# A change to a kernel

A Trainium2 kernel in raw Bass. Each change is traced through the code before it is run; then its result is given, and at the end why.

## The inputs

From the reference program:

~~~python
kernel_name = 'mk_flamingo_gated_d1_seqx_r8_3669c9'
~~~

The reference program's inputs, by name, type and shape:

~~~text
x: float32 [32, 128, 128]
ctx_1024: float32 [32, 120, 128]
mask_SxS2_ik0: int32 [128, 120]
g_xattn: float32 [1]
g_ffn: float32 [1]
L0_xattn_Wq: float32 [128, 128]
L0_xattn_bq: float32 [128]
L0_xattn_Wk: float32 [128, 128]
L0_xattn_bk: float32 [128]
L0_xattn_Wv: float32 [128, 128]
L0_xattn_bv: float32 [128]
L0_xattn_Wo: float32 [128, 128]
L0_xattn_bo: float32 [128]
L0_ffn_gate_w: float32 [128, 8]
L0_ffn_gate_b: float32 [8]
L0_ffn_w1: float32 [8, 128, 512]
L0_ffn_b1: float32 [8, 512]
L0_ffn_w2: float32 [8, 512, 128]
L0_ffn_b2: float32 [8, 128]
~~~

## The kernel

This version passes the check below. Parts that the changes do not touch are left out, as marked.

~~~python
from contextlib import ExitStack
import concourse.bass as bass
from concourse import mybir
F32 = mybir.dt.float32
F32R = mybir.dt.float32r
I32 = mybir.dt.int32
U32 = mybir.dt.uint32
ALU = mybir.AluOpType
ACT = mybir.ActivationFunctionType
AX_X = mybir.AxisListType.X
B, LQ, D = 32, 128, 128
LK = 120
NH, DK = 16, 8
NE, FF = 8, 512
NC = FF // 128
GB = 4
NG = B // GB
HG = 4
NHG = NH // HG
NP = GB * NHG
TOK = GB * LQ
KEYS = GB * LK
EPS = 1e-5
MASKED = -1e30
NS = NP // 2
EXTRAS = {0: ("Z",), 1: ("C", "OT"), 2: ("PROJ", "K"), 3: ("Q",), 4: ("V",), 5: ("Z2",), 6: ("GATE",), 7: ("RANK", "TOT")}
NEXT = ("Z", "C", "K", "Q", "V")
SB = (4, 4)
NB = len(SB)
SB0 = [sum(SB[:b]) for b in range(NB)]
TS = 256
TH = TS // 128
NTB = [(2 * n * TOK + NE * (TS - 1)) // TS for n in SB]
N0 = [sum(NTB[:b]) for b in range(NB)]
NTM = max(NTB)
CAP = max(SB) * TOK
ROWS = NE * CAP + NE * TS
W_B1 = FF + NC * D
W_B2 = W_B1 + NC
WROW = W_B2 + D
NW = 4
ROUTE_1, ROUTE = 4, 17
R_COUNT = 10
NTAB, TAB_AT = 17, 11
NYG = 8
ZROW = 8 * D
SUBS = [4 * (n + 1) for n in NTB]
SUB_FIRST = NS * (SB[0] + 1) + 2
SUB_RATE = 3
DRAIN = NS * NG + NS
def sb_of(F):
    return max(b for b in range(NB) if SB0[b] <= F)
def slot_subs(t):
    if t < SUB_FIRST:
        return []
    return list(range(min((t - SUB_FIRST) * SUB_RATE, SUBS[0]), min((t - SUB_FIRST + 1) * SUB_RATE, SUBS[0])))
def slot_entries(G, s):
    names = []
    for name in EXTRAS.get(s, ()):
        if name in NEXT:
            if G + 1 < NG:
                names.append((name, G + 1))
        elif name == "TOT":
            if G >= 1 and G in [SB0[b] + SB[b] for b in range(NB)]:
                names.append((name, G - 1))
        elif G >= 1:
            names.append((name, G - 1))
    return names
def slot_units(t):
    if t + 1 >= NS * NG:
        return []
    return [2 * (t + 1), 2 * (t + 1) + 1]
def ring_order():
    order = [(name, 0) for name in NEXT] + [("S", 0), ("S", 1)]
    for G in range(NG + 1):
        for s in range(NS):
            order += [("S", n) for n in slot_units(NS * G + s)]
            order += slot_entries(G, s)
    return {key: k for k, key in enumerate(order)}
RING = ring_order()
NA = 4
def at(group, per_group, k):
    return group * per_group + k
def wait(eng, sem, value):
    if value > 0:
        eng.wait_ge(sem, value)
def build(nc, x, ctx, mask, g_x, g_f, wq, bq, wk, bk, wv, bv, wo, bo, gate_w, gate_b, w1, b1, w2, b2,
          ident, sel, iota, hmask, out):
    with ExitStack() as es:
        def sb(name, shape, dt=F32):
            return es.enter_context(nc.sbuf_tensor(name, shape, dt))
        def ps(name):
            return es.enter_context(nc.psum_tensor(name, [128, 512], F32))
        def sem(name):
            return es.enter_context(nc.semaphore(name))
        zs = [nc.dram_tensor(f"zs{b}", [ROWS, D], F32, kind="Internal").ap() for b in range(NB)]
        ys = [nc.dram_tensor(f"ys{b}", [NTB[b] * TS, D], F32, kind="Internal").ap() for b in range(NB)]
        wpk = nc.dram_tensor("wpk", [NE, 128, WROW], F32, kind="Internal").ap()
        b2d = nc.dram_tensor("b2d", [NE, D], F32, kind="Internal").ap()
        X = sb("X", [128, B, D])
        ctx_sb = sb("ctx_sb", [LK, B, D])
        I = sb("I", [128, 128])
# ... lines 103 to 114 left out
        hm = sb("hm", [128, HG])
# ... lines 116 to 123 left out
        wq_sb = sb("wq_sb", [128, NHG, 32])
        wk_sb = sb("wk_sb", [128, NHG, 32])
        bq_raw = sb("bq_raw", [128, NHG])
        bk_raw = sb("bk_raw", [128, NHG])
        bqn = sb("bqn", [128, 1])
        bkn = sb("bkn", [128, 1])
        bkm = sb("bkm", [128, HG])
        wv_sb = sb("wv_sb", [128, D])
        bv_sb = sb("bv_sb", [128, 1])
        bvb = sb("bvb", [128, 128])
        wo_sb = sb("wo_sb", [128, D])
        bo_sb = sb("bo_sb", [128, D])
        wg_sb = sb("wg_sb", [128, NE])
# ... lines 137 to 147 left out
        z1 = sb("z1", [128, GB, D])
        z2 = sb("z2", [128, 2, GB, D])
        z1T = sb("z1T", [128, TOK])
        cT = sb("cT", [128, KEYS])
        Q = sb("Q", [128, 2, TOK])
        Kb = sb("Kb", [128, 2, HG, KEYS])
        V1 = sb("V1", [LK, 2, GB * NH, DK + 1])
        nmax = sb("nmax", [128, 4, HG])
        P = sb("P", [128, 4, HG, LK])
        PT = sb("PT", [LK, 2, HG * LQ])
        orec = sb("orec", [128, NH])
        On = sb("On", [128, GB, D])
        OT = sb("OT", [128, TOK])
        xb = sb("xb", [128, GB, D])
        z2T = sb("z2T", [128, TOK])
        gs = sb("gs", [128, GB, NE])
        top = sb("top", [128, GB, 8])
        idx = sb("idx", [128, GB, 8], U32)
# ... lines 166 to 173 left out
        CU = sb("CU", [128, B + NB, NE], F32R)
# ... lines 175 to 198 left out
        H = sb("H", [128, 2, NC, TS])
# ... lines 200 to 202 left out
        A = [ps(f"A{r}") for r in range(NA)]
        Tb = ps("T")
        Ob = ps("O")
# ... lines 206 to 216 left out
        prep_dve = sem("prep_dve")
        prep_pool = sem("prep_pool")
        tanh_done = sem("tanh_done")
        const_done = sem("const_done")
        bvo_ready = sem("bvo_ready")
        a_ready = sem("a_ready")
# ... lines 223 to 225 left out
        z1_done = sem("z1_done")
        max_done = sem("max_done")
        t_ready = sem("t_ready")
        pt_act = sem("pt_act")
        pt_dve = sem("pt_dve")
        pv_done = sem("pv_done")
        o_free = sem("o_free")
        orec_done = sem("orec_done")
        xb_done = sem("xb_done")
        ln2_step = sem("ln2_step")
        rstd2_done = sem("rstd2_done")
        z2_done = sem("z2_done")
        b2p_ready = sem("b2p_ready")
# ... lines 239 to 255 left out
        N_FIRST = 16 * 8
        N_CONST = 16 * 10
        N_WPK = 16 * (NE + 3)
        X_PARTS = ((GB, 2 * GB), (2 * GB, B))
        C_PARTS = ((0, GB), (GB, 2 * GB), (2 * GB, B))
        def group_x(G):
            return X[:, G * GB:(G + 1) * GB, :]
        def batch_x(G, i):
            return X[:, G * GB + i, :]
        def bank(*key):
            return A[RING[key] % NA]
        def ready(eng, *key):
            eng.wait_ge(a_ready, RING[key] + 1)
        def freed(eng, *key):
            eng.wait_ge(a_free[RING[key] % NA], RING[key] // NA + 1)
        def free_sem(*key):
            return a_free[RING[key] % NA]
        def copied(eng, n):
            if n >= 0:
                eng.wait_ge(pt_dve if n % 2 else pt_act, n // 2 + 1)
        def stores_before(b, i, r):
            return sum(1 for n in range(N0[b] + i) if n % 2 == r)
        def gathers_before(b):
            return 2 * GB * SB0[b]
# ... lines 280 to 326 left out
            def store(b, i):
                n = N0[b] + i
                sp.wait_ge(yo_done, n + 1)
                sp.dma_start(ys[b][i * TS:(i + 1) * TS].rearrange("(h p) d -> p h d", p=128),
                             yo[:, n % 2, :, :]).then_inc(y_out[n % 2], 16)
            def result(G):
                sp.wait_ge(comb_done, 2 * GB * (G + 1))
                sp.dma_start(out[G * GB:(G + 1) * GB].rearrange("b q d -> q b d"), group_x(G)).then_inc(out_done, 16)
# ... lines 335 to 348 left out
        def _(pe):
            mm = nc.tensor.matmul
            def entry(*key):
                k = RING[key]
                wait(pe, a_free[k % NA], k // NA)
                return A[k % NA]
            def z_entry(G):
                a = entry("Z", G)
                pe.wait_ge(z1_done, G + 1)
                for i in range(GB):
                    last = nc.tensor.transpose(a[:, i * LQ:(i + 1) * LQ], z1[:, i, :], I[:])
                last.then_inc(a_ready, 1)
            def c_entry(G):
                a = entry("C", G)
                pe.wait_ge(in_ctx[min(G, 2)], 16)
                for i in range(GB):
                    last = nc.tensor.transpose(a[:, i * LK:(i + 1) * LK], ctx_sb[:, G * GB + i, :], I[0:LK, 0:LK])
                last.then_inc(a_ready, 1)
            def k_entry(G):
                a = entry("K", G)
                freed(pe, "C", G)
                mm(a[:, 0:KEYS], wk_sb[:].rearrange("p g r -> p (g r)"), cT[:], start=True, stop=True).then_inc(a_ready, 1)
            def q_entry(G):
                a = entry("Q", G)
                freed(pe, "Z", G)
                mm(a[:], wq_sb[:].rearrange("p g r -> p (g r)"), z1T[:], start=True, stop=True).then_inc(a_ready, 1)
            def v_entry(G):
                a = entry("V", G)
                freed(pe, "C", G)
                for i in range(GB):
                    last = mm(a[0:LK, i * D:(i + 1) * D], cT[:, i * LK:(i + 1) * LK], wv_sb[:], start=True, stop=True)
                last.then_inc(a_ready, 1)
            def scores(n):
                G, u = divmod(n, NP)
                i, g = divmod(u, NHG)
                a = entry("S", n)
                if u == 0:
                    freed(pe, "Q", G)
                    freed(pe, "K", G)
                r = slice(32 * g, 32 * g + 32)
                mm(a[:, 0:HG * LK].rearrange("p (j k) -> p j k", j=HG), Q[r, G % 2, i * LQ:(i + 1) * LQ],
                   Kb[r, G % 2, :, i * LK:(i + 1) * LK], start=True, stop=False, tile_position=(32 * g, 0))
            def add_mask(n):
                mm(bank("S", n)[:, 0:HG * LK].rearrange("p (j k) -> p j k", j=HG), I_r[:],
                   mb_r[:].unsqueeze(1).broadcast_to((128, HG, LK)), start=False, stop=True).then_inc(a_ready, 1)
            def transposes(n):
                freed(pe, "S", n)
                copied(pe, n - 1)
                for j in range(HG):
                    last = nc.tensor.transpose(Tb[0:LK, j * LQ:(j + 1) * LQ], P[:, n % 4, j, :], I[:])
                last.then_inc(t_ready, 1)
            def values(n):
                G, u = divmod(n, NP)
                i, g = divmod(u, NHG)
                copied(pe, n)
                if u == 0:
                    freed(pe, "V", G)
                if g == 0:
                    pe.wait_ge(o_free, n // NHG + 1)
                for j in range(HG):
                    h = j * NHG + g
                    last = mm(Ob[:, h * (DK + 1):(h + 1) * (DK + 1)], PT[:, n % 2, j * LQ:(j + 1) * LQ],
                              V1[:, G % 2, i * NH + h, :], start=True, stop=True)
                last.then_inc(pv_done, 1)
            def ot_entry(G):
                a = entry("OT", G)
                pe.wait_ge(o_free, at(G, GB, GB) + 1)
                for i in range(GB):
                    last = nc.tensor.transpose(a[:, i * LQ:(i + 1) * LQ], On[:, i, :], I[:])
                last.then_inc(a_ready, 1)
            def proj_entry(G):
                a = entry("PROJ", G)
                freed(pe, "OT", G)
                for i in range(GB):
                    last = mm(a[:, i * D:(i + 1) * D], OT[:, i * LQ:(i + 1) * LQ], wo_sb[:], start=True, stop=True)
                last.then_inc(a_ready, 1)
            def z2_entry(F):
                a = entry("Z2", F)
                pe.wait_ge(z2_done, F + 1)
                for i in range(GB):
                    last = nc.tensor.transpose(a[:, i * LQ:(i + 1) * LQ], z2[:, F % 2, i, :], I[:])
                last.then_inc(a_ready, 1)
            def gate_entry(F):
                a = entry("GATE", F)
                freed(pe, "Z2", F)
                for i in range(GB):
                    last = mm(a[:, i * NE:(i + 1) * NE], z2T[:, i * LQ:(i + 1) * LQ], wg_sb[:], start=True, stop=True)
                last.then_inc(a_ready, 1)
            def rank_entry(F):
                a, c0 = entry("RANK", F), F * GB + sb_of(F)
                pe.wait_ge(route_step, at(F, ROUTE, R_COUNT))
                mm(a[:, 0:GB * NE], tri[:], Mh[:].rearrange("p i e -> p (i e)"), start=True, stop=False)
                mm(a[:, 0:GB * NE], ones[:], CU[:, c0:c0 + GB, :].rearrange("p i e -> p (i e)"), start=False,
                   stop=True).then_inc(a_ready, 1)
            def total_entry(F):
                a = entry("TOT", F)
                mm(a[:, 0:NE], ones[:], CU[:, F * GB + sb_of(F) + GB, :], start=True, stop=True).then_inc(a_ready, 1)
            entries = {"Z": z_entry, "C": c_entry, "K": k_entry, "Q": q_entry, "V": v_entry, "OT": ot_entry, "PROJ": proj_entry,
                       "Z2": z2_entry, "GATE": gate_entry, "RANK": rank_entry, "TOT": total_entry}
            def u_bank(b, half):
                return Ub if b < NB - 1 or half == 0 else Tb
            def tile_transposes(b, i):
                n = N0[b] + i
                pe.wait_ge(z_in[n % NW], 16 * (n // NW + 1))
                wait(pe, yo_done, N0[b] + max(i - 2, 0))
                wait(pe, zt_done, n)
                for h in range(TH):
                    last = nc.tensor.transpose(Yb[:, (TH + h) * 128:(TH + h + 1) * 128], zin[:, n % NW, h, :], I[:])
                last.then_inc(zt_ready, 1)
            def first_product(b, i, half):
                n = N0[b] + i
# ... lines 460 to 462 left out
                if b < NB - 1 or (i == 0 and half == 0):
                    wait(pe, h_done, NC * n + 2 * half)
                elif i == 0:
                    copied(pe, NG * NP - 2)
                    copied(pe, NG * NP - 1)
                else:
                    wait(pe, h_done, NC * n - 2 + 2 * half)
                for c in (2 * half, 2 * half + 1):
                    last = mm(u_bank(b, half)[:, (c % 2) * TS:(c % 2 + 1) * TS], wbuf[:, n % NW, c * 128:(c + 1) * 128],
                              zT[:, n % 2, :], start=True, stop=True)
                last.then_inc(u_ready, 1)
            def second_product(b, i, h):
                n = N0[b] + i
                if h == 0:
                    pe.wait_ge(h_done, NC * (n + 1))
                    pe.wait_ge(zt_done, N0[b] + min(i + 3, NTB[b]))
                    wait(pe, yo_done, n)
                for c in range(NC):
                    last = mm(Yb[:, h * 128:(h + 1) * 128], H[:, n % 2, c, h * 128:(h + 1) * 128],
                              wbuf[:, n % NW, FF + c * D:FF + (c + 1) * D], start=(c == 0), stop=(c == NC - 1))
                if h == TH - 1:
                    last.then_inc(y_ready, 1)
            def sub(b, k):
                i, q = divmod(k, 4)
                if q < 2:
                    if q == 1 and i + 1 < NTB[b]:
                        tile_transposes(b, i + 1)
                    if i < NTB[b]:
                        first_product(b, i, q)
                elif i >= 1:
                    second_product(b, i - 1, q - 2)
            def slot(G, s):
                t = NS * G + s
                ks = slot_subs(t)
                done = NG * NP
                if 0 <= 2 * t - 2 < done:
                    transposes(2 * t - 2)
                if 0 <= 2 * t - 3 < done:
                    values(2 * t - 3)
                for k in ks[0:1]:
                    sub(0, k)
                for n in slot_units(t):
                    scores(n)
                for n in slot_units(t):
                    add_mask(n)
                for k in ks[1:2]:
                    sub(0, k)
                for name, g in slot_entries(G, s):
                    entries[name](g)
                for k in ks[2:3]:
                    sub(0, k)
                if 0 <= 2 * t - 1 < done:
                    transposes(2 * t - 1)
                if 0 <= 2 * t - 2 < done:
                    values(2 * t - 2)
                for k in ks[3:]:
                    sub(0, k)
                if t + 1 == SUB_FIRST:
                    tile_transposes(0, 0)
            pe.wait_ge(in_first, N_FIRST)
            z_entry(0)
            c_entry(0)
            pe.wait_ge(prep_dve, 4)
            k_entry(0)
            q_entry(0)
            v_entry(0)
            pe.wait_ge(in_const, N_CONST)
            nc.tensor.transpose(Tb[0:NE, 0:D], b2_sb[:], I[:]).then_inc(b2p_ready, 1)
            pe.wait_ge(prep_dve, 14)
            mm(Ob[:, 0:D], bvb[:], wo_sb[:], start=True, stop=True).then_inc(bvo_ready, 1)
            for n in range(2):
                scores(n)
            for n in range(2):
                add_mask(n)
            pe.wait_ge(prep_dve, 16)
            pe.wait_ge(b2t_done, 1)
            for G in range(NG + 1):
                for s in range(NS):
                    slot(G, s)
            for k in range(min((DRAIN - SUB_FIRST) * SUB_RATE, SUBS[0]), SUBS[0]):
                sub(0, k)
# ... lines 544 to 548 left out
        def _(act):
            def exps(n):
                act.wait_ge(max_done, n + 1)
                wait(act, t_ready, n - 3)
                a = bank("S", n)
                for j in range(HG):
                    ins = nc.scalar.activation(P[:, n % 4, j, :], a[:, j * LK:(j + 1) * LK], ACT.Exp,
                                               bias=nmax[:, n % 4, j:j + 1], scale=mtmp[:, 3:4])
                ins.then_inc(free_sem("S", n), 1)
            def copy_pt(n):
                act.wait_ge(t_ready, n + 1)
                wait(act, pv_done, n - 1)
                nc.scalar.copy(PT[:, n % 2, :], Tb[0:LK, :]).then_inc(pt_act, 1)
            def evict(name, G):
                key = (name, G)
                a = bank(*key)
                if name == "Z":
                    ready(act, *key)
                    nc.scalar.copy(z1T[:], a[:]).then_inc(free_sem(*key), 1)
                elif name == "C":
                    ready(act, *key)
                    nc.scalar.copy(cT[:], a[:, 0:KEYS]).then_inc(free_sem(*key), 1)
                elif name == "K":
                    ready(act, *key)
                    for j in range(HG):
                        ins = nc.scalar.activation(Kb[:, G % 2, j, :], a[:, 0:KEYS], ACT.Identity,
                                                   bias=bkm[:, j:j + 1], scale=hm[:, j:j + 1])
                    ins.then_inc(free_sem(*key), 1)
                elif name == "Q":
                    ready(act, *key)
                    nc.scalar.activation(Q[:, G % 2, :], a[:], ACT.Identity, bias=bqn[:, 0:1]).then_inc(free_sem(*key), 1)
                elif name == "OT":
                    ready(act, *key)
                    nc.scalar.copy(OT[:], a[:]).then_inc(free_sem(*key), 1)
                elif name == "Z2":
                    ready(act, *key)
                    nc.scalar.copy(z2T[:], a[:]).then_inc(free_sem(*key), 1)
            def hidden(b, i, half):
                n = N0[b] + i
                act.wait_ge(u_ready, 2 * n + half + 1)
                wait(act, y_ready, n - 1)
                u = Ub if b < NB - 1 or half == 0 else Tb
                for c in (2 * half, 2 * half + 1):
                    nc.scalar.activation(H[:, n % 2, c, :], u[:, (c % 2) * TS:(c % 2 + 1) * TS], ACT.Relu,
                                         bias=wbuf[:, n % NW, W_B1 + c:W_B1 + c + 1]).then_inc(h_done, 1)
            def sub(b, k):
                i, q = divmod(k, 4)
                if q < 2 and i < NTB[b]:
                    hidden(b, i, q)
            def slot(G, s):
                t = NS * G + s
                ks = slot_subs(t)
                done = NG * NP
                if G >= 1 and s == NS - 1:
                    act.wait_ge(route_step, at(G - 1, ROUTE, ROUTE_1))
                    nc.scalar.activation(ediff[:], diff[:], ACT.Exp).then_inc(ediff_done, 1)
                if 2 * t < done:
                    exps(2 * t)
                if 2 * t + 1 < done:
                    exps(2 * t + 1)
                if 0 <= 2 * t - 2 < done:
                    copy_pt(2 * t - 2)
                for k in ks[0:2]:
                    sub(0, k)
                for name, g in slot_entries(G, s):
                    evict(name, g)
                for k in ks[2:]:
                    sub(0, k)
            act.wait_ge(in_const, N_CONST)
            nc.scalar.activation(tx[:], gx[:], ACT.Tanh).then_inc(tanh_done, 1)
            nc.scalar.activation(tf[:], gf[:], ACT.Tanh).then_inc(tanh_done, 1)
            act.wait_ge(prep_dve, 4)
            for name in NEXT:
                evict(name, 0)
            act.wait_ge(b2p_ready, 1)
            nc.scalar.copy(b2t[:], Tb[0:NE, 0:D]).then_inc(b2t_done, 1)
            act.wait_ge(prep_dve, 12)
            for G in range(NG + 1):
                for s in range(NS):
                    slot(G, s)
            for k in range(min((DRAIN - SUB_FIRST) * SUB_RATE, SUBS[0]), SUBS[0]):
                sub(0, k)
            for b in range(1, NB):
                for k in range(SUBS[b]):
                    sub(b, k)
        @block.gpsimd
        def _(pool):
            def rstd(mv, r, done, G):
                nc.gpsimd.tensor_tensor(r[:, 0, :], mv[:, :, 1], eps4[:], ALU.add).then_inc(done, 1)
                pool.wait_ge(done, at(G, 2, 1))
                nc.gpsimd.tensor_tensor(r[:, 1, :], r[:, 0, :], mhalf4[:], ALU.pow).then_inc(done, 1)
            def residual_base(G):
                if G >= 1:
                    freed(pool, "PROJ", G - 1)
                nc.gpsimd.tensor_tensor(xb[:], group_x(G), bo_sb[:].unsqueeze(1).broadcast_to((128, GB, D)),
                                        ALU.add).then_inc(xb_done, 1)
            def scatter(F):
                if F in SB0:
                    pool.wait_ge(zs_clear[sb_of(F)], 16)
                pool.wait_ge(z2_done, F + 1)
                pool.wait_ge(route_step, at(F, ROUTE, ROUTE))
                for i in range(GB):
                    for k in range(2):
                        nc.gpsimd.indirect_dma_start(
                            out=zs[sb_of(F)], out_offset=bass.IndirectOffsetOnAxis(ap=posu[:, F, k, i:i + 1], axis=0),
                            in_=z2[:, F % 2, i, :], in_offset=None).then_inc(scat[F % 2], 16)
            def gather(b, m):
                n = gathers_before(b) + m
                i, k = divmod(n, 2)
                wait(pool, comb_done, n - NYG + 1)
                nc.gpsimd.indirect_dma_start(
                    out=yg[:, n % NYG, :], out_offset=None, in_=ys[b],
                    in_offset=bass.IndirectOffsetOnAxis(ap=ypos[:, i // GB, k, i % GB:i % GB + 1], axis=0),
                ).then_inc(yg_in[n % NYG], 16)
            def slot(G, s):
                t = NS * G + s
                if G >= 1 and s == 3:
                    pool.wait_ge(ln2_step, at(G - 1, 2, 2))
                    rstd(mv2, rstd2, rstd2_done, G - 1)
                if G < NG and s == 5:
                    residual_base(G)
                if s == NS - 1:
                    if G + 2 < NG:
                        pool.wait_ge(ln1_step, at(G + 2, 2, 2))
                        rstd(mv1, rstd1, rstd1_done, G + 2)
                    if G >= 1:
                        scatter(G - 1)
            nc.gpsimd.memset(eps4[:], EPS)
            nc.gpsimd.memset(mhalf4[:], -0.5)
            nc.gpsimd.iota(it_i[:], pattern=[[1, 32]], base=0, channel_multiplier=0).then_inc(prep_pool, 1)
            nc.gpsimd.iota(tri_i[:], pattern=[[1, 128]], base=0, channel_multiplier=-1).then_inc(prep_pool, 1)
            nc.gpsimd.memset(zero[:], 0.0).then_inc(prep_pool, 1)
            for b in range(NB):
                nc.gpsimd.memset(CU[:, SB0[b] * GB + b, :].bitcast(F32), 0.0)
            nc.gpsimd.memset(V1[:, :, :, DK:DK + 1], 1.0).then_inc(const_done, 1)
            pool.wait_ge(const_done, 1)
            for G in range(2):
                pool.wait_ge(ln1_step, at(G, 2, 2))
                rstd(mv1, rstd1, rstd1_done, G)
            pool.wait_ge(prep_dve, 17)
            pool.wait_ge(o_free, 1)
            for G in range(NG + 1):
                for s in range(NS):
                    slot(G, s)
            for b in range(NB):
                pool.wait_ge(table_step, NTAB * (b + 1))
                for r in range(2):
                    pool.wait_ge(y_out[r], 16 * stores_before(b, NTB[b], r))
                for m in range(2 * SB[b] * GB):
                    gather(b, m)
        @block.vector
        def _(dve):
            v = nc.vector
            def apart():
                v.memset(spare[0:1, :], 0.0)
            def stats(stat, mv, G, step):
                for i in range(GB):
                    ins = v.bn_stats(stat[:, i, :], batch_x(G, i))
                ins.then_inc(step, 1)
                dve.wait_ge(step, at(G, 2, 1))
                apart()
                for i in range(GB):
                    ins = v.bn_aggr(mv[:, i, :], stat[:, i, :])
                ins.then_inc(step, 1)
            def normalise(dst, G, mv, r, done, r_done):
                dve.wait_ge(r_done, at(G, 2, 2))
                for i in range(GB):
                    ins = v.tensor_scalar(dst[:, i, :], batch_x(G, i), mv[:, i, 0:1], r[:, 1, i:i + 1],
                                          ALU.subtract, ALU.mult)
                ins.then_inc(done, 1)
            def values_in(G):
                ready(dve, "V", G)
                a = bank("V", G)
                ins = v.tensor_copy(V1[:, G % 2, :, 0:DK], a[0:LK, :].rearrange("p (h d) -> p h d", d=DK))
                ins.then_inc(free_sem("V", G), 1)
            def row_max(n):
                ready(dve, "S", n)
                if n >= 4:
                    freed(dve, "S", n - 4)
                v.tensor_reduce(nmax[:, n % 4, :], bank("S", n)[:, 0:HG * LK].rearrange("p (j k) -> p j k", j=HG),
                                AX_X, ALU.max, negate=True).then_inc(max_done, 1)
            def copy_pt(n):
                dve.wait_ge(t_ready, n + 1)
                wait(dve, pv_done, n - 1)
                v.tensor_copy(PT[:, n % 2, :], Tb[0:LK, :]).then_inc(pt_dve, 1)
            def unload(k):
                dve.wait_ge(pv_done, NHG * (k + 1))
                G, i = divmod(k, GB)
                o = Ob[:, 0:NH * (DK + 1)].rearrange("p (h e) -> p h e", h=NH)
                v.reciprocal(orec[:], o[:, :, DK]).then_inc(orec_done, 1)
                dve.wait_ge(orec_done, k + 1)
                if i == 0 and G >= 1:
                    ready(dve, "OT", G - 1)
                v.tensor_tensor(On[:, i, :].rearrange("p (h d) -> p h d", h=NH), o[:, :, 0:DK],
                                orec[:].unsqueeze(2).broadcast_to((128, NH, DK)), ALU.mult).then_inc(o_free, 1)
            def residual(G):
                ready(dve, "PROJ", G)
                dve.wait_ge(xb_done, G + 1)
                v.tensor_tensor(group_x(G), bank("PROJ", G)[:].rearrange("p (i d) -> p i d", i=GB), xb[:],
                                ALU.add).then_inc(free_sem("PROJ", G), 1)
                freed(dve, "PROJ", G)
                apart()
                stats(stat2, mv2, G, ln2_step)
            def route(F, part):
                count = [(0, 4, 14)[part]]
                def then(ins, needed=True):
                    count[0] += 1
                    ins.then_inc(route_step, 1)
                    if needed:
                        dve.wait_ge(route_step, at(F, ROUTE, count[0]))
                if part == 0:
                    ready(dve, "GATE", F)
                    v.tensor_tensor(gs[:], bank("GATE", F)[:, 0:GB * NE].rearrange("p (i e) -> p i e", i=GB),
                                    bg_sb[:].unsqueeze(1).broadcast_to((128, GB, NE)),
                                    ALU.add).then_inc(free_sem("GATE", F), 1)
                    freed(dve, "GATE", F)
                    apart()
                    for i in range(GB):
                        ins = v.max(top[:, i, :], gs[:, i, :])
                    then(ins)
                    apart()
                    for i in range(GB):
                        ins = v.max_index(idx[:, i, :], top[:, i, :], gs[:, i, :])
                    then(ins)
                    then(v.tensor_tensor(diff[:], top[:, :, 1], top[:, :, 0], ALU.subtract), False)
                    then(v.tensor_copy(idxf[:], idx[:, :, 0:2]))
                    assert count[0] == ROUTE_1
                    c0 = F * GB + sb_of(F)
                    for k in range(2):
                        ins = v.tensor_tensor(hot[:, F, k, :, :], iota_sb[:].unsqueeze(1).broadcast_to((128, GB, NE)),
                                              idxf[:, :, k].unsqueeze(2).broadcast_to((128, GB, NE)), ALU.is_equal)
                    then(ins)
                    then(v.tensor_tensor(Mh[:], hot[:, F, 0, :, :], hot[:, F, 1, :, :], ALU.add))
                    for i in range(GB):
                        then(v.tensor_tensor(CU[:, c0 + i + 1, :], CU[:, c0 + i, :].bitcast(F32),
                                             Mh[:, i, :].bitcast(F32), ALU.add))
                    assert count[0] == R_COUNT
                else:
                    ready(dve, "RANK", F)
                    v.tensor_tensor(pe8[:], bank("RANK", F)[:, 0:GB * NE].rearrange("p (i e) -> p i e", i=GB),
                                    ebase[:].unsqueeze(1).broadcast_to((128, GB, NE)),
                                    ALU.add).then_inc(free_sem("RANK", F), 1)
                    freed(dve, "RANK", F)
                    count[0] = R_COUNT
                    then(v.tensor_tensor(pm[:], hot[:, F, :, :, :], pe8[:].unsqueeze(1).broadcast_to((128, 2, GB, NE)), ALU.mult))
                    then(v.tensor_reduce(posf[:, F, :, :], pm[:], AX_X, ALU.add))
                    then(v.tensor_copy(posu[:, F, :, :], posf[:, F, :, :]), False)
                    dve.wait_ge(ediff_done, F + 1)
                    then(v.tensor_scalar(esum[:], ediff[:], 1.0, None, ALU.add))
                    then(v.reciprocal(prec[:], esum[:]))
                    then(v.tensor_scalar(pw[:, F, 0, :], prec[:], tf[:, 0:1], None, ALU.mult))
                    then(v.tensor_tensor(pw[:, F, 1, :], pw[:, F, 0, :], ediff[:], ALU.mult), False)
                    assert count[0] == ROUTE
            def table(b):
                NT, BG = NTB[b], SB[b]
                count = [0]
                def then(ins, needed=True):
                    count[0] += 1
                    ins.then_inc(table_step, 1)
                    if needed:
                        dve.wait_ge(table_step, NTAB * b + count[0])
# ... lines 810 to 813 left out
                                ALU.is_lt).then_inc(free_sem("TOT", last), 1)
# ... lines 815 to 838 left out
            def tile_in(b, i):
                n = N0[b] + i
                dve.wait_ge(zt_ready, n + 1)
                wait(dve, u_ready, 2 * (n - 1))
                v.tensor_copy(zT[:, n % 2, :], Yb[:, TH * 128:2 * TH * 128]).then_inc(zt_done, 1)
            def tile_out(b, i):
                n = N0[b] + i
                dve.wait_ge(y_ready, n + 1)
                wait(dve, y_out[n % 2], 16 * stores_before(b, i, n % 2))
                v.tensor_tensor(yo[:, n % 2, :, :], Yb[:, 0:TH * 128].rearrange("p (h d) -> p h d", h=TH),
                                wbuf[:, n % NW, W_B2:WROW].unsqueeze(1).broadcast_to((128, TH, D)),
                                ALU.add).then_inc(yo_done, 1)
            def sub(b, k):
                i, q = divmod(k, 4)
                if q == 1 and i + 1 < NTB[b]:
                    tile_in(b, i + 1)
                if q == 3 and i >= 1:
                    tile_out(b, i - 1)
            def combine(m):
                i, k = divmod(m, 2)
                G, r = divmod(i, GB)
                dve.wait_ge(yg_in[m % NYG], 16 * (m // NYG + 1))
                if k:
                    dve.wait_ge(comb_done, m)
                v.scalar_tensor_tensor(batch_x(G, r), yg[:, m % NYG, :], pw[:, G, k, r:r + 1], batch_x(G, r),
                                       ALU.mult, ALU.add).then_inc(comb_done, 1)
            def slot(G, s):
                t = NS * G + s
                done = NG * NP
                if s == 0 and G + 1 < NG:
                    ready(dve, "Z", G)
                    normalise(z1, G + 1, mv1, rstd1, z1_done, rstd1_done)
                if s == 3 and G >= 1:
                    residual(G - 1)
                if s == 4 and G >= 1:
                    if G >= 3:
                        dve.wait_ge(scat[(G - 1) % 2], 16 * 2 * GB * ((G - 1) // 2))
                    normalise(z2[:, (G - 1) % 2, :, :], G - 1, mv2, rstd2, z2_done, rstd2_done)
                for n in slot_units(t):
                    row_max(n)
                if s == 6 and G >= 1:
                    route(G - 1, 0)
                if t >= 3 and t % 2 == 1 and (t - 3) // 2 < B:
                    unload((t - 3) // 2)
                for k in slot_subs(t)[0:3]:
                    sub(0, k)
                if 0 <= 2 * t - 1 < done:
                    copy_pt(2 * t - 1)
                if t + 1 == SUB_FIRST:
                    tile_in(0, 0)
                if ("V", G + 1) in slot_entries(G, s):
                    values_in(G + 1)
                for k in slot_subs(t)[3:]:
                    sub(0, k)
                if s == 5 and G + 2 < NG:
                    if G == 0:
                        dve.wait_ge(in_x[1], 16)
                    stats(stat1, mv1, G + 2, ln1_step)
                if s == NS - 1 and G >= 1:
                    route(G - 1, 1)
                if ("TOT", G - 1) in slot_entries(G, s):
                    table(sb_of(G - 1))
            done = [0]
            def made(ins, needed=True):
                done[0] += 1
                ins.then_inc(prep_dve, 1)
                if needed:
                    dve.wait_ge(prep_dve, done[0])
            dve.wait_ge(in_first, N_FIRST)
            isq = 1.0 / float(DK) ** 0.5
            stats(stat1, mv1, 0, ln1_step)
            made(v.tensor_scalar(wq_sb[:], wq_sb[:], isq, None, ALU.mult), False)
            for g in range(NHG):
                r = slice(32 * g, 32 * g + 32)
                v.tensor_scalar(bqn[r, :], bq_raw[r, g:g + 1], isq, None, ALU.mult)
                ins = v.tensor_copy(bkn[r, :], bk_raw[r, g:g + 1])
            made(ins)
            made(v.tensor_scalar(bkm[:], hm[:], bkn[:, 0:1], None, ALU.mult), False)
            made(v.tensor_copy(I_r[:], I[:]), False)
            normalise(z1, 0, mv1, rstd1, z1_done, rstd1_done)
            dve.wait_ge(in_const, N_CONST)
            made(v.tensor_scalar(mbias[:], mask_i[:], 0.0, MASKED, ALU.is_equal, ALU.mult))
            made(v.tensor_reduce(mtmp[:, 0:1], mbias[:], AX_X, ALU.max))
            made(v.tensor_scalar(mtmp[:, 1:2], mtmp[:, 0:1], 0.0, None, ALU.is_equal))
# ... lines 923 to 932 left out
            dve.wait_ge(prep_pool, 3)
            made(v.tensor_scalar(tri[:], tri_i[:], 0.0, None, ALU.is_gt), False)
            v.tensor_scalar(ebase[:], it[:, 0:NE], float(CAP), None, ALU.mult)
            v.tensor_scalar(jt[:], it[:, 0:NE], float(TS), None, ALU.mult)
            made(v.tensor_tensor(upto[:], it[:, 0:NE].unsqueeze(1).broadcast_to((128, NE, NE)),
                                 it[:, 0:NE].unsqueeze(2).broadcast_to((128, NE, NE)), ALU.is_le))
            dve.wait_ge(const_done, 1)
            values_in(0)
            for n in range(2):
                row_max(n)
            dve.wait_ge(bvo_ready, 1)
            v.tensor_tensor(bo_sb[:], Ob[:, 0:D], bo_sb[:], ALU.add).then_inc(o_free, 1)
            dve.wait_ge(in_x[0], 16)
            stats(stat1, mv1, 1, ln1_step)
# ... lines 947 to 961 left out
def kernel(x, ctx_1024, mask_SxS2_ik0, g_xattn, g_ffn, L0_xattn_Wq, L0_xattn_bq, L0_xattn_Wk, L0_xattn_bk,
# ... lines 963 to 969 left out
    def stacked(w):
        return np.ascontiguousarray(np.transpose(np.asarray(w)[rows], (2, 0, 1)))
    def stacked_bias(b):
        return np.ascontiguousarray(np.asarray(b)[rows].T)
# ... lines 974 to 993 left out
    for name, v in arrays.items():
        named[f"in_{name}"] = v
        args.append(nc.dram_tensor(f"in_{name}", v.shape, mybir.dt.from_np(v.dtype), kind="ExternalInput").ap())
    out = nc.dram_tensor("out_0", (B, LQ, D), F32, kind="ExternalOutput").ap()
# ... lines 998 to 1001 left out
~~~

## The check

Each version is built for the chip and then run in the instruction-level simulator with its race detector on. The run must end, and the outputs must be finite and agree with the reference within bounds. A version can fail by a data race, a semaphore race, a deadlock, NaN or inf, wrong values, a read of memory that it has not written, or a refusal by the build. The simulator fills memory that was never written with NaN and refuses most reads of bytes that still belong to an earlier tile.

## Change 1, to the kernel above

~~~diff
--- before.py
+++ after.py
@@ -23,7 +23,7 @@
 EPS = 1e-5
 MASKED = -1e30
 NS = NP // 2
-EXTRAS = {0: ("Z",), 1: ("C", "OT"), 2: ("PROJ", "K"), 3: ("Q",), 4: ("V",), 5: ("Z2",), 6: ("GATE",), 7: ("RANK", "TOT")}
+EXTRAS = {0: ("Z",), 1: ("C",), 2: ("PROJ", "K"), 3: ("Q",), 4: ("V",), 5: ("Z2",), 6: ("GATE",), 7: ("RANK", "TOT")}
 NEXT = ("Z", "C", "K", "Q", "V")
 SB = (4, 4)
 NB = len(SB)
@@ -43,6 +43,7 @@
 R_COUNT = 10
 NTAB, TAB_AT = 17, 11
 NYG = 8
+NPT = 8
 ZROW = 8 * D
 SUBS = [4 * (n + 1) for n in NTB]
 SUB_FIRST = NS * (SB[0] + 1) + 2
@@ -127,7 +128,6 @@
         bk_raw = sb("bk_raw", [128, NHG])
         bqn = sb("bqn", [128, 1])
         bkn = sb("bkn", [128, 1])
-        bkm = sb("bkm", [128, HG])
         wv_sb = sb("wv_sb", [128, D])
         bv_sb = sb("bv_sb", [128, 1])
         bvb = sb("bvb", [128, 128])
@@ -151,12 +151,13 @@
         cT = sb("cT", [128, KEYS])
         Q = sb("Q", [128, 2, TOK])
         Kb = sb("Kb", [128, 2, HG, KEYS])
-        V1 = sb("V1", [LK, 2, GB * NH, DK + 1])
+        Kt = sb("Kt", [128, KEYS])
+        Vm = sb("Vm", [LK, 2, GB * HG, NHG * (32 + DK)])
+        oneV = sb("oneV", [LK, NHG, 32])
         nmax = sb("nmax", [128, 4, HG])
         P = sb("P", [128, 4, HG, LK])
-        PT = sb("PT", [LK, 2, HG * LQ])
-        orec = sb("orec", [128, NH])
-        On = sb("On", [128, GB, D])
+        PT = sb("PT", [LK, NPT, HG * LQ])
+        orec = sb("orec", [128, LQ])
         OT = sb("OT", [128, TOK])
         xb = sb("xb", [128, GB, D])
         z2T = sb("z2T", [128, TOK])
@@ -229,6 +230,7 @@
         pt_act = sem("pt_act")
         pt_dve = sem("pt_dve")
         pv_done = sem("pv_done")
+        kb_done = sem("kb_done")
         o_free = sem("o_free")
         orec_done = sem("orec_done")
         xb_done = sem("xb_done")
@@ -384,7 +386,7 @@
                 a = entry("S", n)
                 if u == 0:
                     freed(pe, "Q", G)
-                    freed(pe, "K", G)
+                    pe.wait_ge(kb_done, G + 1)
                 r = slice(32 * g, 32 * g + 32)
                 mm(a[:, 0:HG * LK].rearrange("p (j k) -> p j k", j=HG), Q[r, G % 2, i * LQ:(i + 1) * LQ],
                    Kb[r, G % 2, :, i * LK:(i + 1) * LK], start=True, stop=False, tile_position=(32 * g, 0))
@@ -397,28 +399,27 @@
                 for j in range(HG):
                     last = nc.tensor.transpose(Tb[0:LK, j * LQ:(j + 1) * LQ], P[:, n % 4, j, :], I[:])
                 last.then_inc(t_ready, 1)
-            def values(n):
-                G, u = divmod(n, NP)
-                i, g = divmod(u, NHG)
-                copied(pe, n)
-                if u == 0:
+            def values(k):
+                G, i = divmod(k, GB)
+                copied(pe, NHG * k + NHG - 2)
+                copied(pe, NHG * k + NHG - 1)
+                if i == 0:
                     freed(pe, "V", G)
-                if g == 0:
-                    pe.wait_ge(o_free, n // NHG + 1)
-                for j in range(HG):
-                    h = j * NHG + g
-                    last = mm(Ob[:, h * (DK + 1):(h + 1) * (DK + 1)], PT[:, n % 2, j * LQ:(j + 1) * LQ],
-                              V1[:, G % 2, i * NH + h, :], start=True, stop=True)
+                pe.wait_ge(o_free, k + 1)
+                for g in range(NHG):
+                    for j in range(HG):
+                        mm(Ob[32 * j:32 * j + 32, 0:LQ], Vm[:, G % 2, i * HG + j, 32 * g:32 * g + 32],
+                           PT[:, (NHG * k + g) % NPT, j * LQ:(j + 1) * LQ],
+                           start=(g == 0), stop=(g == NHG - 1), tile_position=(0, 32 * j))
+                for g in range(NHG):
+                    for j in range(HG):
+                        last = mm(Ob[32 * j:32 * j + 32, LQ:2 * LQ], oneV[:, g, :],
+                                  PT[:, (NHG * k + g) % NPT, j * LQ:(j + 1) * LQ],
+                                  start=(g == 0), stop=(g == NHG - 1), tile_position=(0, 32 * j))
                 last.then_inc(pv_done, 1)
-            def ot_entry(G):
-                a = entry("OT", G)
-                pe.wait_ge(o_free, at(G, GB, GB) + 1)
-                for i in range(GB):
-                    last = nc.tensor.transpose(a[:, i * LQ:(i + 1) * LQ], On[:, i, :], I[:])
-                last.then_inc(a_ready, 1)
             def proj_entry(G):
                 a = entry("PROJ", G)
-                freed(pe, "OT", G)
+                pe.wait_ge(o_free, at(G, GB, GB) + 1)
                 for i in range(GB):
                     last = mm(a[:, i * D:(i + 1) * D], OT[:, i * LQ:(i + 1) * LQ], wo_sb[:], start=True, stop=True)
                 last.then_inc(a_ready, 1)
@@ -443,7 +444,7 @@
             def total_entry(F):
                 a = entry("TOT", F)
                 mm(a[:, 0:NE], ones[:], CU[:, F * GB + sb_of(F) + GB, :], start=True, stop=True).then_inc(a_ready, 1)
-            entries = {"Z": z_entry, "C": c_entry, "K": k_entry, "Q": q_entry, "V": v_entry, "OT": ot_entry, "PROJ": proj_entry,
+            entries = {"Z": z_entry, "C": c_entry, "K": k_entry, "Q": q_entry, "V": v_entry, "PROJ": proj_entry,
                        "Z2": z2_entry, "GATE": gate_entry, "RANK": rank_entry, "TOT": total_entry}
             def u_bank(b, half):
                 return Ub if b < NB - 1 or half == 0 else Tb
@@ -497,8 +498,8 @@
                 done = NG * NP
                 if 0 <= 2 * t - 2 < done:
                     transposes(2 * t - 2)
-                if 0 <= 2 * t - 3 < done:
-                    values(2 * t - 3)
+                if t >= 3 and t % 2 == 1 and (t - 3) // 2 < B:
+                    values((t - 3) // 2)
                 for k in ks[0:1]:
                     sub(0, k)
                 for n in slot_units(t):
@@ -513,8 +514,6 @@
                     sub(0, k)
                 if 0 <= 2 * t - 1 < done:
                     transposes(2 * t - 1)
-                if 0 <= 2 * t - 2 < done:
-                    values(2 * t - 2)
                 for k in ks[3:]:
                     sub(0, k)
                 if t + 1 == SUB_FIRST:
@@ -522,19 +521,19 @@
             pe.wait_ge(in_first, N_FIRST)
             z_entry(0)
             c_entry(0)
-            pe.wait_ge(prep_dve, 4)
+            pe.wait_ge(prep_dve, 3)
             k_entry(0)
             q_entry(0)
             v_entry(0)
             pe.wait_ge(in_const, N_CONST)
             nc.tensor.transpose(Tb[0:NE, 0:D], b2_sb[:], I[:]).then_inc(b2p_ready, 1)
-            pe.wait_ge(prep_dve, 14)
+            pe.wait_ge(prep_dve, 13)
             mm(Ob[:, 0:D], bvb[:], wo_sb[:], start=True, stop=True).then_inc(bvo_ready, 1)
             for n in range(2):
                 scores(n)
             for n in range(2):
                 add_mask(n)
-            pe.wait_ge(prep_dve, 16)
+            pe.wait_ge(prep_dve, 15)
             pe.wait_ge(b2t_done, 1)
             for G in range(NG + 1):
                 for s in range(NS):
@@ -557,8 +556,8 @@
                 ins.then_inc(free_sem("S", n), 1)
             def copy_pt(n):
                 act.wait_ge(t_ready, n + 1)
-                wait(act, pv_done, n - 1)
-                nc.scalar.copy(PT[:, n % 2, :], Tb[0:LK, :]).then_inc(pt_act, 1)
+                wait(act, pv_done, n // NHG - 1)
+                nc.scalar.copy(PT[:, n % NPT, :], Tb[0:LK, :]).then_inc(pt_act, 1)
             def evict(name, G):
                 key = (name, G)
                 a = bank(*key)
@@ -570,16 +569,11 @@
                     nc.scalar.copy(cT[:], a[:, 0:KEYS]).then_inc(free_sem(*key), 1)
                 elif name == "K":
                     ready(act, *key)
-                    for j in range(HG):
-                        ins = nc.scalar.activation(Kb[:, G % 2, j, :], a[:, 0:KEYS], ACT.Identity,
-                                                   bias=bkm[:, j:j + 1], scale=hm[:, j:j + 1])
-                    ins.then_inc(free_sem(*key), 1)
+                    wait(act, kb_done, G)
+                    nc.scalar.activation(Kt[:], a[:, 0:KEYS], ACT.Identity, bias=bkn[:, 0:1]).then_inc(free_sem(*key), 1)
                 elif name == "Q":
                     ready(act, *key)
                     nc.scalar.activation(Q[:, G % 2, :], a[:], ACT.Identity, bias=bqn[:, 0:1]).then_inc(free_sem(*key), 1)
-                elif name == "OT":
-                    ready(act, *key)
-                    nc.scalar.copy(OT[:], a[:]).then_inc(free_sem(*key), 1)
                 elif name == "Z2":
                     ready(act, *key)
                     nc.scalar.copy(z2T[:], a[:]).then_inc(free_sem(*key), 1)
@@ -617,12 +611,12 @@
             act.wait_ge(in_const, N_CONST)
             nc.scalar.activation(tx[:], gx[:], ACT.Tanh).then_inc(tanh_done, 1)
             nc.scalar.activation(tf[:], gf[:], ACT.Tanh).then_inc(tanh_done, 1)
-            act.wait_ge(prep_dve, 4)
+            act.wait_ge(prep_dve, 3)
             for name in NEXT:
                 evict(name, 0)
             act.wait_ge(b2p_ready, 1)
             nc.scalar.copy(b2t[:], Tb[0:NE, 0:D]).then_inc(b2t_done, 1)
-            act.wait_ge(prep_dve, 12)
+            act.wait_ge(prep_dve, 11)
             for G in range(NG + 1):
                 for s in range(NS):
                     slot(G, s)
@@ -637,6 +631,13 @@
                 nc.gpsimd.tensor_tensor(r[:, 0, :], mv[:, :, 1], eps4[:], ALU.add).then_inc(done, 1)
                 pool.wait_ge(done, at(G, 2, 1))
                 nc.gpsimd.tensor_tensor(r[:, 1, :], r[:, 0, :], mhalf4[:], ALU.pow).then_inc(done, 1)
+            def masked_keys(G):
+                freed(pool, "K", G)
+                if G >= 2:
+                    ready(pool, "S", NP * (G - 1) - 1)
+                for j in range(HG):
+                    ins = nc.gpsimd.tensor_scalar(Kb[:, G % 2, j, :], Kt[:], hm[:, j:j + 1], None, ALU.mult)
+                ins.then_inc(kb_done, 1)
             def residual_base(G):
                 if G >= 1:
                     freed(pool, "PROJ", G - 1)
@@ -665,6 +666,8 @@
                 if G >= 1 and s == 3:
                     pool.wait_ge(ln2_step, at(G - 1, 2, 2))
                     rstd(mv2, rstd2, rstd2_done, G - 1)
+                if G + 1 < NG and s == 3:
+                    masked_keys(G + 1)
                 if G < NG and s == 5:
                     residual_base(G)
                 if s == NS - 1:
@@ -680,12 +683,17 @@
             nc.gpsimd.memset(zero[:], 0.0).then_inc(prep_pool, 1)
             for b in range(NB):
                 nc.gpsimd.memset(CU[:, SB0[b] * GB + b, :].bitcast(F32), 0.0)
-            nc.gpsimd.memset(V1[:, :, :, DK:DK + 1], 1.0).then_inc(const_done, 1)
+            nc.gpsimd.memset(oneV[:], 0.0).then_inc(const_done, 1)
             pool.wait_ge(const_done, 1)
+            for g in range(NHG):
+                nc.gpsimd.memset(oneV[:, g, DK * g:DK * g + DK], 1.0)
+            nc.gpsimd.memset(Vm[:], 0.0).then_inc(const_done, 1)
+            pool.wait_ge(const_done, 2)
             for G in range(2):
                 pool.wait_ge(ln1_step, at(G, 2, 2))
                 rstd(mv1, rstd1, rstd1_done, G)
-            pool.wait_ge(prep_dve, 17)
+            masked_keys(0)
+            pool.wait_ge(prep_dve, 16)
             pool.wait_ge(o_free, 1)
             for G in range(NG + 1):
                 for s in range(NS):
@@ -719,7 +727,8 @@
             def values_in(G):
                 ready(dve, "V", G)
                 a = bank("V", G)
-                ins = v.tensor_copy(V1[:, G % 2, :, 0:DK], a[0:LK, :].rearrange("p (h d) -> p h d", d=DK))
+                ins = v.tensor_copy(Vm[:, G % 2, :, :].rearrange("p b (g c) -> p (b g) c", g=NHG)[:, :, 0:DK],
+                                    a[0:LK, :].rearrange("p (h d) -> p h d", d=DK))
                 ins.then_inc(free_sem("V", G), 1)
             def row_max(n):
                 ready(dve, "S", n)
@@ -729,18 +738,16 @@
                                 AX_X, ALU.max, negate=True).then_inc(max_done, 1)
             def copy_pt(n):
                 dve.wait_ge(t_ready, n + 1)
-                wait(dve, pv_done, n - 1)
-                v.tensor_copy(PT[:, n % 2, :], Tb[0:LK, :]).then_inc(pt_dve, 1)
+                wait(dve, pv_done, n // NHG - 1)
+                v.tensor_copy(PT[:, n % NPT, :], Tb[0:LK, :]).then_inc(pt_dve, 1)
             def unload(k):
-                dve.wait_ge(pv_done, NHG * (k + 1))
+                dve.wait_ge(pv_done, k + 1)
                 G, i = divmod(k, GB)
-                o = Ob[:, 0:NH * (DK + 1)].rearrange("p (h e) -> p h e", h=NH)
-                v.reciprocal(orec[:], o[:, :, DK]).then_inc(orec_done, 1)
+                v.reciprocal(orec[:], Ob[:, LQ:2 * LQ]).then_inc(orec_done, 1)
                 dve.wait_ge(orec_done, k + 1)
                 if i == 0 and G >= 1:
-                    ready(dve, "OT", G - 1)
-                v.tensor_tensor(On[:, i, :].rearrange("p (h d) -> p h d", h=NH), o[:, :, 0:DK],
-                                orec[:].unsqueeze(2).broadcast_to((128, NH, DK)), ALU.mult).then_inc(o_free, 1)
+                    ready(dve, "PROJ", G - 1)
+                v.tensor_tensor(OT[:, i * LQ:(i + 1) * LQ], Ob[:, 0:LQ], orec[:], ALU.mult).then_inc(o_free, 1)
             def residual(G):
                 ready(dve, "PROJ", G)
                 dve.wait_ge(xb_done, G + 1)
@@ -874,12 +881,12 @@
                     if G >= 3:
                         dve.wait_ge(scat[(G - 1) % 2], 16 * 2 * GB * ((G - 1) // 2))
                     normalise(z2[:, (G - 1) % 2, :, :], G - 1, mv2, rstd2, z2_done, rstd2_done)
+                if t >= 3 and t % 2 == 1 and (t - 3) // 2 < B:
+                    unload((t - 3) // 2)
                 for n in slot_units(t):
                     row_max(n)
                 if s == 6 and G >= 1:
                     route(G - 1, 0)
-                if t >= 3 and t % 2 == 1 and (t - 3) // 2 < B:
-                    unload((t - 3) // 2)
                 for k in slot_subs(t)[0:3]:
                     sub(0, k)
                 if 0 <= 2 * t - 1 < done:
@@ -913,7 +920,6 @@
                 v.tensor_scalar(bqn[r, :], bq_raw[r, g:g + 1], isq, None, ALU.mult)
                 ins = v.tensor_copy(bkn[r, :], bk_raw[r, g:g + 1])
             made(ins)
-            made(v.tensor_scalar(bkm[:], hm[:], bkn[:, 0:1], None, ALU.mult), False)
             made(v.tensor_copy(I_r[:], I[:]), False)
             normalise(z1, 0, mv1, rstd1, z1_done, rstd1_done)
             dve.wait_ge(in_const, N_CONST)
@@ -936,7 +942,7 @@
             v.tensor_scalar(jt[:], it[:, 0:NE], float(TS), None, ALU.mult)
             made(v.tensor_tensor(upto[:], it[:, 0:NE].unsqueeze(1).broadcast_to((128, NE, NE)),
                                  it[:, 0:NE].unsqueeze(2).broadcast_to((128, NE, NE)), ALU.is_le))
-            dve.wait_ge(const_done, 1)
+            dve.wait_ge(const_done, 2)
             values_in(0)
             for n in range(2):
                 row_max(n)
~~~

### Trace

1. The diff in order.
 - EXTRAS drops "OT"; RING positions shift and remaining A banks are reassigned.
 - NPT = 8 is added; `bkm` goes.
 - V1 becomes `Vm` [LK, 2, 16, 160]; `Kt`, `oneV` are new; PT grows to 8 slots; `orec` becomes [128, LQ]; `On` goes.
 - Semaphore `kb_done` is new; `scores` waits on it instead of `freed(pe, "K", G)`.
 - `values(k)` runs once per batch into `Ob[:, 0:256]`, with column tiles; `ot_entry` goes; `proj_entry` waits on `o_free`.
 - `prep_dve` thresholds fall by one on PE, ACT and Pool.
 - ACT evicts K into `Kt`; Pool's `masked_keys` fills `Kb`.
 - Pool's preamble gets the `oneV` and `Vm` memsets, with `const_done` up to 2, and `masked_keys(0)` after two `rstd` calls.
 - DVE: `values_in`, `copy_pt`, `unload` are rewritten; `unload` moves ahead of `row_max`.

2. Ring. EXTRAS, `ring_order`, the `entries` map and `evict` all drop "OT". The start order is Z0=0, C0=1, K0=2, Q0=3, V0=4, S0=5, S1=6. Banks are A0, A1, A2, A3, A0, A1, A2. S0 therefore needs `a_free[1]` >= 1, given by C's eviction. The waits are computed from RING, so they follow the shift.

3. `prep_dve`. The removed `made(... bkm ...)` was the third increment: wq is 1, the bqn/bkn block is 2, bkm was 3 and I_r was 4. Now I_r is 3. Every later threshold falls by one: 4 to 3, 12 to 11, 14 to 13, 16 to 15, 17 to 16. The counts agree. `bkn` is written by count 2, before ACT's wait for 3.

4. `Vm` geometry. A head block is 40 columns wide, four to a row of 160. `values` takes columns 32g to 32g+31. Value g sits at 40g to 40g+7, which in slice 32g is offset 8g to 8g+7. For g=3 the slice is 96 to 127 and the value 120 to 127. For g=0 the slice 0 to 31 holds only value 0, since value 1 starts at 40. Slice 1 is 32 to 63 and holds 40 to 47; slice 2 is 64 to 95 and holds 80 to 87. Each product adds one head's eight rows and zeros elsewhere. The order `p (b g) c` gives h = 4j+g, as Kb's masking has it; the Vm index `i * HG + j` matches. `oneV[:, g, 8g:8g+8]` puts the sum in the same rows. This closes.

5. Accumulation in Ob. Within a quadrant, columns 0:128 form a group of four opened by g=0, closed before the second group opens at columns 128:256. The Trainium skill's PSUM page says the opening matmul clears only bits, over bank and quadrant, not data; the first group is complete by then, so its data stays. Different j are different quadrants. This closes.

6. PT reuse. `copy_pt(n)` waits `pv_done >= n // 4 - 1`. For n=8 that is 1: batch 0's products, which read slots 0 to 3, are finished, and slot 0 is free. For n=4 it is 0 and slots 4 to 7 are fresh. Batch k's slots are filled before `values(k)` through both `copied` waits. This closes.

7. Startup with `masked_keys(0)`: who must move first? Pool's preamble, in order:
 `for G in range(2): pool.wait_ge(ln1_step, at(G, 2, 2)); rstd(...)`, then `masked_keys(0)`.
 `at(0,2,2)` is 2 and `at(1,2,2)` is 4. So Pool reaches `masked_keys(0)` only after `ln1_step` is 4.

8. Who raises `ln1_step`? Only DVE's `stats(stat1, mv1, ...)`, two per call. `stats(stat1, mv1, 0, ln1_step)` runs right after `in_first`, giving 2. `stats(stat1, mv1, 1, ln1_step)` is the last printed preamble line, after `values_in(0)`, `for n in range(2): row_max(n)`, the `bvo_ready` wait and the `in_x[0]` wait. The group-2 call comes later still, in slot 5. Thus 3 and 4 come after `row_max(0)` in DVE's queue.

9. What does `row_max(0)` need? `ready(dve, "S", 0)` is `a_ready >= 6`. The first five increments are Z, C, K, Q, V. The sixth is `add_mask(0)`, issued after `scores(0)` and `scores(1)` on PE.

10. What does `scores(0)` need? With n=0, G=0, u=0, the line `pe.wait_ge(kb_done, G + 1)` asks for 1. The only increment of `kb_done` is the last instruction of `masked_keys`, and the first call is `masked_keys(0)` on Pool, behind `ln1_step >= 4`.

11. Could something break this ring? The steps before it do proceed: rstd 0 lets z1 be normalised, PE transposes Z, ACT evicts K into `Kt` and `freed("K", 0)` is met. `const_done` reaches 2, because both memsets precede the rstd loop. Then PE stands at `kb_done >= 1`, DVE at `a_ready >= 6` with `a_ready` = 5, and Pool at `ln1_step >= 4` with `ln1_step` = 2. The architecture page of the Trainium skill says each engine has its own instruction stream and they synchronise only through semaphores; and no later instruction of Pool overtakes its wait. The omitted DVE preamble lines stand before `row_max`; the printed call for group 1 stands after it, and nothing printed shows another raise. In the old code `scores` depended on ACT's K eviction alone, so Pool's wait for group 1 was harmless; the new Pool work is what ties the ring.

12. Remaining places, briefly. `masked_keys(G+1)` at slot 3 reuses a Kb half after S of `NP*(G-1)-1` is ready, in order on PE. `Kt` is rewritten only after `kb_done >= G`. `unload` writing OT waits for PROJ of the previous group, and PROJ waits on `o_free`. Moving `unload` before `row_max` leaves its `values` earlier on PE in the same slot, so no second ring appears. DVE's values write follows `const_done` 2, after the zeroing. None of these fails earlier.

13. Weighing. The geometry, counts and reuse waits close. The ring Pool (`ln1_step` 4), DVE (`a_ready` 6), PE (`kb_done` 1) is met on every schedule in the preamble, before any output. The forecast is a hang at startup.

Verdict before the run: it deadlocks (chance of passing: 3 in 100).

### Result

The version deadlocked.

~~~text
DeadlockException: Deadlock detected!
simulate(): machine quiescent with 47 timeline(s) still parked — deadlock:
  core 0 I-1569: parked on SemWait { wait: SyncWait { sync_type: semaphore, id: 131, ant_name: Some("kb_done"), wait_mode: sem_ge_imm, wait_value: Some(1), wait_reg: None }, receive_overhead_ns: 29 }
  core 0 I-5328: parked on SemWait { wait: SyncWait { sync_type: semaphore, id: 126, ant_name: Some("max_done"), wait_mode: sem_ge_imm, wait_value: Some(1), wait_reg: None }, receive_overhead_ns: 8 }
[cut]
~~~

## Trying a fix

Steps 7 to 11 found this fault. The first message line is PE in `scores(0)`, parked on `kb_done` at 1; the second is ACT's `exps(0)` on `max_done` at 1, behind `row_max(0)`. The list is cut. `masked_keys(0)` must precede Pool's wait for `ln1_step` at 4.

~~~diff
--- before.py
+++ after.py
@@ -693,5 +693,6 @@
                 pool.wait_ge(ln1_step, at(G, 2, 2))
                 rstd(mv1, rstd1, rstd1_done, G)
-            masked_keys(0)
+                if G == 0:
+                    masked_keys(0)
             pool.wait_ge(prep_dve, 16)
             pool.wait_ge(o_free, 1)
~~~

After `rstd` for group 0, Z and K proceed, so `masked_keys(0)` needs nothing behind `scores(0)`. It raises `kb_done`, which frees PE, then `row_max(0)`, then `ln1_step` 4. No count moves. Later calls at slot 3 precede the next group's scores in slot 7. The remaining risk is a fault never reached so far: the interleaved column-tile groups in `Ob`, or a race on `Kt` or `Vm`. Those waits close on reading, so a pass is likely. Chance of passing: 83 in 100.

The patched version passed the check.

The pass confirms that `masked_keys(0)` placed after the first `rstd` lets the kernel start and finish correctly in the simulator; the patched version was not run on a chip. The patch cures the fault and keeps the whole change. Pool now puts `masked_keys(0)` ahead of group 1's `rstd`. Raising `ln1_step` for group 1 before `row_max(0)` on DVE is another place to mend, which no run tested.

## Why change 1 failed

The rule comes from the code: a wait whose increment stands behind that same wait, through any chain of engines, is never met. Before the change, `scores` took K through `freed(pe, "K", G)`, raised by ACT's eviction, so Pool's group 1 wait stood before nothing that `scores(0)` needed. A chip would hang too: the Trainium skill's page on hangs names unsatisfiable semaphore waits as a cause.

The trace in hindsight. The forecast was right. Steps 7 to 10 decided it, and their counts hold when recounted.

Step 11 has one false phrase, "`scores` depended on ACT's K eviction alone": the old lines also hold `freed(pe, "Q", G)`, and `entry` waits for the bank. The conclusion stands, since none of these needs Pool's group 1 work. Step 12 has an index slip: `NP * (G - 1) - 1` is written with the G inside `masked_keys`, so the call `masked_keys(G + 1)` waits for S of `NP * G - 1`. That is the last unit to read that half of `Kb`, and the step's conclusion stands.

Step 11 rests partly on left-out DVE preamble lines, and the result fits that reading. The pass of the patched version supports steps 3 to 6 and the conclusions of step 12 in the simulator, as the patch leaves those lines alone.

To carry over. When a producer moves to another engine, list for each of its calls every wait that stands before it on that engine or inside it, and check that none needs work queued behind the consumer's wait for that call.
